# A change to a kernel

A Trainium2 kernel in raw Bass. Each change is traced through the code before it is run; then its result is given, and at the end why.

## The inputs

From the reference program:

~~~python
kernel_name = 'mk_decoder_preln_d1_seqx_r8_6a9439'
~~~

The reference program's inputs, by name, type and shape:

~~~text
x: float32 [4, 256, 128]
ctx_1024: float32 [4, 64, 128]
L0_attn_w_qkv: float32 [128, 384]
L0_attn_ln_w: float32 [128]
L0_attn_w_proj: float32 [128, 128]
L0_xattn_ln_gamma: float32 [128]
L0_xattn_ln_beta: float32 [128]
L0_xattn_w_q: float32 [128, 1024]
L0_xattn_w_kv: float32 [128, 2048]
L0_xattn_w_out: float32 [1024, 128]
L0_xattn_b_out: float32 [128]
L0_xattn_gate: float32 [1]
L0_ffn_router_w: float32 [16, 128]
L0_ffn_bias: float32 [16]
L0_ffn_gate_w: float32 [16, 128, 128]
L0_ffn_up_w: float32 [16, 128, 128]
L0_ffn_down_w: float32 [16, 128, 128]
L0_ffn_sh_gate_w: float32 [128, 256]
L0_ffn_sh_up_w: float32 [128, 256]
L0_ffn_sh_down_w: float32 [256, 128]
~~~

## The kernel

This version passes the check below. Parts that the changes do not touch are left out, as marked.

~~~python
from contextlib import ExitStack
import concourse.bass as bass
from concourse import mybir
F32 = mybir.dt.float32
F32R = mybir.dt.float32r
ALU = mybir.AluOpType
ACT = mybir.ActivationFunctionType
AX = mybir.AxisListType
P = 128
QUAD = 32
def decoder_layer(
    nc: bass.Bass,
# ... lines 13 to 33 left out
):
    B, T, D = x_in.shape
    NT = B * T // P
    TPB = T // P
    LS = 32
    HD = 8
    H1 = D // HD
    NR = 4
    NG = P // LS
    HR = H1 // NR
    VA = HR * (HD + 1)
    CTX = ctx_in.shape[1]
# ... lines 46 to 48 left out
    NPAIR = H2 // 2
    E, _, F = gate_w.shape
    NSH = sh_gate_w.shape[1] // F
    NE = E + NSH
    NGRP = 4
    EPG = E // NGRP
    TOPK = 4
# ... lines 56 to 61 stand in the diff
    assert D == P and F == P and CTX == 64 and HR == 4 and NR * QUAD == P and LS == QUAD
    with ExitStack() as ctx:
        def sb(name, shape, dt=F32):
            return ctx.enter_context(nc.sbuf_tensor(name, shape, dt))
        def sem(name):
            return ctx.enter_context(nc.semaphore(name))
        bank = [ctx.enter_context(nc.psum_tensor(f"bank{i}", [P, 512], F32)) for i in range(4, 8)]
        wide = ctx.enter_context(nc.psum_tensor("wide", [P, 4, 512], F32))
        bank = [wide[:, i, :] for i in range(4)] + [b[:, :] for b in bank]
        wqkv_sb = sb("wqkv_sb", [P, 3 * D])
        wproj_sb = sb("wproj_sb", [P, D])
        wq_sb = sb("wq_sb", [P, INNER])
        wkv_sb = sb("wkv_sb", [P, 2 * INNER])
        wout_sb = sb("wout_sb", [P, NPAIR, D])
        lnw_col = sb("lnw_col", [P, 1])
        gamma_col = sb("gamma_col", [P, 1])
        beta_col = sb("beta_col", [P, 1])
        row = sb("row", [1, D + E + 1])
        rowb = sb("rowb", [P, D + E + 1])
# ... lines 81 to 89 stand in the diff
        headsel = sb("headsel", [P, H1])
        hmask = sb("hmask", [P, HR])
        wq_col = sb("wq_col", [P, 1])
        half = sb("half", [P, 2])
        tgate = sb("tgate", [P, 1])
        bias_out = sb("bias_out", [P, D])
        x = sb("x", [P, NT, D])
        stats = sb("stats", [P, 3, 2, 6])
        mv = sb("mv", [P, 3, NT, 2])
        ve = sb("ve", [P, 3, NT, 1])
        rstd = sb("rstd", [P, 3, NT, 1])
        xn = sb("xn", [P, 3, 2, D])
        xnT = sb("xnT", [P, 2, P])
        sq = sb("sq", [P, 2, D])
# ... lines 104 to 106 left out
        qkn = sb("qkn", [P, 2, 2, D])
        qT = sb("qT", [P, 2, P])
        kbd = sb("kbd", [P, 2, NG, HR, LS])
        vbd = sb("vbd", [P, 3, NG, NR, HR, HD + 1])
        s1 = sb("s1", [P, 2, H1, LS])
        mx1 = sb("mx1", [P, 2, H1])
        p1 = sb("p1", [P, 2, H1 * LS])
        p1T = sb("p1T", [P, NR, P])
        rs1 = sb("rs1", [P, H1])
        yn = sb("yn", [P, H1, HD])
        yT = sb("yT", [P, P])
# ... lines 118 to 124 stand in the diff
        s2 = sb("s2", [P, H2, CTX])
        mx2 = sb("mx2", [P, 2, H2])
        p2 = sb("p2", [P, 3, H2, CTX])
        sum2 = sb("sum2", [P, 2, H2])
        rs2 = sb("rs2", [P, 2, H2])
        p2T = sb("p2T", [P, NPAIR, P])
        xb = sb("xb", [P, 2, D])
        x3T = sb("x3T", [P, 2, P])
        x3hi = sb("x3hi", [P, NT * P], F32R)
        x3lo = sb("x3lo", [P, NT * P], F32R)
        eneg = sb("eneg", [P, NT, E])
        score = sb("score", [P, NT, E])
        biased = sb("biased", [P, NT, E])
        r_a = sb("r_a", [P, NT, E])
        r_b = sb("r_b", [P, NT, E])
        r_c = sb("r_c", [P, NT, E])
        r_p = sb("r_p", [P, NT, NGRP, 2])
        r_q = sb("r_q", [P, NT, NGRP, 2])
        r_g = sb("r_g", [P, 6, NT, NGRP])
        cmp_a = sb("cmp_a", [P, NT, NGRP, NGRP])
        cmp_b = sb("cmp_b", [P, NT, NGRP, NGRP])
        lower = sb("lower", [P, NGRP, NGRP])
# ... lines 147 to 157 stand in the diff
        row_l = sem("row_loaded")
        rw_l = sem("router_loaded")
        ctx_l = sem("ctx_loaded")
        wq_l = sem("wq_loaded")
# ... lines 162 to 171 stand in the diff
        hm_r = sem("hmask_ready")
        rowb_r = sem("rowb_ready")
        tg_r = sem("tgate_ready")
        bo_r = sem("bias_out_ready")
        bn_s = [sem(f"bn{i}") for i in range(3)]
        mv_s = [sem(f"mv{i}") for i in range(3)]
        ve_s = [sem(f"ve{i}") for i in range(3)]
        rstd_s = [sem(f"rstd{i}") for i in range(3)]
        xn_s = [sem(f"xn{i}") for i in range(3)]
        xT_s = [sem(f"xT{i}") for i in range(3)]
# ... lines 182 to 208 left out
        f_copied = sem("fold_copied")
# ... lines 210 to 222 left out
        wsplit_hi = sem("w_hi")
        wsplit_lo = sem("w_lo")
        x3T_s = sem("x3T_copied")
        x3hi_s = sem("x3hi")
        x3lo_s = sem("x3lo")
# ... lines 228 to 231 left out
        route = sem("route_step")
        comb_s = sem("combine_ready")
        h_s = sem("h_done")
        u_s = sem("u_done")
        sil_s = sem("silu_done")
        g_s = sem("act_done")
        y_s = sem("down_done")
        acc_s = sem("accumulated")
        T1, QK, FOLD, PV = bank[4], bank[5], bank[6], bank[7]
# ... lines 241 to 262 stand in the diff
            sp.dma_start(ctx_sb[:, :, :], ctx_in.rearrange("(n c) s d -> (c s) n d", c=2)).then_inc(ctx_l, 16)
            sp.dma_start(lnw_col[:, :], ln_w.rearrange("(p o) -> p o", o=1)).then_inc(small_l, 16)
            sp.dma_start(gamma_col[:, :], gamma.rearrange("(p o) -> p o", o=1)).then_inc(small_l, 16)
            sp.dma_start(beta_col[:, :], beta.rearrange("(p o) -> p o", o=1)).then_inc(small_l, 16)
            sp.dma_start(row[:, 0:D], b_out.rearrange("(o d) -> o d", o=1)).then_inc(row_l, 16)
            sp.dma_start(row[:, D:D + E], router_bias.rearrange("(o d) -> o d", o=1)).then_inc(row_l, 16)
            sp.dma_start(row[:, D + E:D + E + 1], gate.rearrange("(o d) -> o d", o=1)).then_inc(row_l, 16)
            sp.dma_start(wq_sb[:, :], w_q).then_inc(wq_l, 16)
            sp.dma_start(wkv_sb[:, :], w_kv).then_inc(wkv_l, 16)
            sp.dma_start(wproj_sb[:, :], w_proj).then_inc(wproj_l, 16)
            sp.dma_start(wout_sb[:, :, :], w_out.rearrange("(j p) d -> p j d", p=P)).then_inc(wout_l, 16)
# ... lines 274 to 287 stand in the diff
                sp.dma_start(ot[t], x[:, t, :]).then_inc(stored, 16)
# ... lines 289 to 344 stand in the diff
                                   rs2[:, t % 2, :].unsqueeze(2).to_broadcast([P, H2, CTX]),
                                   ALU.mult).then_inc(pn2_s, 1)
            def add_bias(t):
                pool.wait_ge(res1_s, t + 1)
# ... lines 349 to 379 stand in the diff
                    sc.wait_ge(v_s, t - 1)
                sc.copy(xnT[:, t % 2, :], T1[:, 0:P]).then_inc(xnT_s, 1)
            def squares(t):
                sc.wait_ge(qk_s, t + 1)
                for n in range(2):
                    if t >= 1:
                        sc.wait_ge(ss_s, 2 * t)
                    sc.activation(sq[:, n, :], QK[:, n * D:(n + 1) * D], ACT.Square,
                                  accum_out=ss[:, t, n:n + 1]).then_inc(ss_s, 1)
            def scale_qk(t):
# ... lines 390 to 392 left out
                for n in range(2):
                    sc.activation(qkn[:, t % 2, n, :], QK[:, n * D:(n + 1) * D], ACT.Copy,
                                  scale=rqk[:, t, n:n + 1]).then_inc(qkn_s, 1)
# ... lines 396 to 402 stand in the diff
                    qs = slice(QUAD * h, QUAD * (h + 1))
                    sc.copy(vbd[qs, t % 3, :, :, h, 0:HD],
                            T1[qs, VCOL:VCOL + P].rearrange("p (g r d) -> p g r d", g=NG, r=NR)).then_inc(vbd_s, 1)
            def copy_qT(t):
# ... lines 407 to 411 left out
                sc.activation(qT[:, t % 2, :], T1[:, P:2 * P], ACT.Copy, scale=wq_col[:, :]).then_inc(qT_s, 1)
# ... lines 413 to 417 left out
            def copy_p1T(t):
# ... lines 419 to 421 left out
                sc.copy(p1T[:, :, :].rearrange("p r q -> p (r q)"), PV[:, :]).then_inc(p1Tc_s, 1)
            def copy_yT(t):
# ... lines 424 to 426 left out
                sc.copy(yT[:, :], PV[:, 2 * P:3 * P]).then_inc(yT_s, 1)
            def copy_fold(u):
                kind, j = u
                n = unit_no[u]
                sc.wait_ge(f_ready, n + 1)
                if kind == "ctx":
                    sc.copy(ctxT[:, :, :].rearrange("p b s -> p (b s)"), FOLD[:, 0:B * CTX]).then_inc(f_copied, 1)
                elif kind == "wq":
                    sc.activation(wqT[:, 4 * j:4 * j + 4, :].rearrange("p j d -> p (j d)"), FOLD[:, :], ACT.Copy,
# ... lines 436 to 446 stand in the diff
                    sc.copy(qk_fold[:, :, j, :], FOLD[:, :].rearrange("p (b s) -> p b s", b=B)).then_inc(f_copied, 1)
                else:
                    sc.activation(vo_fold[:, j, :, :].rearrange("p b d -> p (b d)"), FOLD[:, :], ACT.Copy,
                                  scale=tgate[:, :]).then_inc(f_copied, 1)
            def copy_xn2T(t):
                sc.wait_ge(xT_s[1], t + 1)
# ... lines 453 to 456 left out
                sc.activation(xn2T[:, t % 2, :], T1[:, 0:P], ACT.Identity, scale=gamma_col[:, :],
# ... lines 458 to 464 left out
            def copy_p2T(t):
                for n in range(2):
# ... lines 467 to 469 left out
                    sc.copy(p2T[:, 4 * n:4 * n + 4, :].rearrange("p j q -> p (j q)"), PT2[n]).then_inc(p2Tc_s, 1)
            def copy_x3T(t):
                sc.wait_ge(xT_s[2], t + 1)
                if t >= 2:
                    sc.wait_ge(x3lo_s, t - 1)
                    sc.wait_ge(lg_s, t - 1)
                sc.copy(x3T[:, t % 2, :], T1[:, P:2 * P]).then_inc(x3T_s, 1)
                sc.wait_ge(x3T_s, t + 1)
                sc.copy(x3hi[:, t * P:(t + 1) * P], x3T[:, t % 2, :]).then_inc(x3hi_s, 1)
# ... lines 479 to 485 stand in the diff
                if 2 <= i < NT + 2:
                    copy_p1T(i - 2)
                if i < NT:
# ... lines 489 to 494 stand in the diff
                for u in us[1:2]:
                    copy_fold(u)
                if i < NT:
# ... lines 498 to 506 left out
                if i == NT:
                    sc.wait_ge(rwT_p, 1)
                    sc.copy(rwT[:, :], T1[:, 3 * P:3 * P + E]).then_inc(rwT_s, 1)
# ... lines 510 to 514 left out
                    copy_x3T(i - NT - 4)
                if NT + 1 <= i < 2 * NT + 1:
# ... lines 517 to 527 stand in the diff
                dve.bn_stats(stats[:, n, t % 2, :], x[:, t, :]).then_inc(bn_s[n], 1)
                dve.wait_ge(bn_s[n], t + 1)
                dve.bn_aggr(mv[:, n, t, :], stats[:, n, t % 2, :]).then_inc(mv_s[n], 1)
            def norm_apply(n, t):
                dve.wait_ge(rstd_s[n], t + 1)
                if t >= 2:
                    dve.wait_ge(xT_s[n], t - 1)
                dve.tensor_scalar(xn[:, n, t % 2, :], x[:, t, :], mv[:, n, t, 0:1], rstd[:, n, t, :],
                                  ALU.subtract, ALU.mult).then_inc(xn_s[n], 1)
# ... lines 537 to 586 left out
            def softmax2_sum(t):
                dve.wait_ge(p2_s, t + 1)
                dve.tensor_reduce(sum2[:, t % 2, :], p2[:, t % 3, :, :], AX.X, ALU.add).then_inc(sum2_s, 1)
# ... lines 590 to 593 left out
            def residual2(t):
                dve.wait_ge(o2_s, t + 1)
                dve.wait_ge(xb_s, t + 1)
                dve.wait_ge(xn_s[1], t + 1)
                dve.tensor_tensor(x[:, t, :], OUT2[:, 0:D], xb[:, t % 2, :], ALU.add).then_inc(res2_s, 1)
            def split_x3(t):
                dve.wait_ge(x3hi_s, t + 1)
                dve.tensor_tensor(x3lo[:, t * P:(t + 1) * P], x3T[:, t % 2, :],
# ... lines 602 to 608 stand in the diff
                    dve.wait_ge(headsel_r, 2)
                    dve.tensor_reduce(hmask[:, :], headsel[:, :].rearrange("p (r h) -> p h r", r=NR), AX.X,
                                      ALU.add).then_inc(hm_r, 1)
                    dve.wait_ge(hm_r, 1)
                    dve.wait_ge(small_l, 48)
                    dve.tensor_scalar(hmask[:, :], hmask[:, :], lnw_col[:, :], None, ALU.mult).then_inc(hm_r, 1)
                    dve.tensor_scalar(wq_col[:, :], lnw_col[:, :], float(HD) ** -0.5, None, ALU.mult).then_inc(hm_r, 1)
# ... lines 616 to 622 left out
                if i + 1 < NT:
                    dve.wait_ge(x_in_s[i + 1], 16)
# ... lines 625 to 637 stand in the diff
                    softmax2_sum(i - NT - 2)
                if NT + 4 <= i < 2 * NT + 4:
# ... lines 640 to 644 left out
            step = [0]
            def then(ins):
# ... lines 647 to 740 stand in the diff
                pe.wait_ge(xn_s[n], t + 1)
                pe.transpose(dst, xn[:, n, t % 2, :], ident[:, :]).then_inc(xT_s[n], 1)
            def project_qkv(t):
# ... lines 744 to 748 left out
                pe.matmul(QK[:, 0:2 * D], xnT[:, t % 2, :], wqkv_sb[:, 0:2 * D], start=True, stop=True).then_inc(qk_s, 1)
            def project_v(t):
                for h in range(HR):
                    wv = wqkv_sb[:, 2 * D:3 * D].rearrange("p (r h d) -> p r h d", r=NR, h=HR)[:, :, h, :]
                    for g in range(NG):
# ... lines 754 to 796 left out
            def fold(u):
# ... lines 798 to 805 left out
                elif kind == "wq":
                    pe.wait_ge(wq_l, 16)
                    for m in range(4):
                        last = pe.transpose(FOLD[:, m * P:(m + 1) * P], wq_sb[:, (4 * j + m) * P:(4 * j + m + 1) * P],
                                            ident[:, :])
                elif kind == "kv":
                    pe.wait_ge(wkv_l, 16)
                    for m in range(2):
                        last = pe.matmul(FOLD[:, m * B * CTX:(m + 1) * B * CTX],
                                         wkv_sb[:, m * INNER + j * P:m * INNER + (j + 1) * P],
                                         ctxT[:, :, :].rearrange("p b s -> p (b s)"), start=True, stop=True)
                elif kind == "A":
                    last = pe.matmul(FOLD[:, :], wqT[:, j, :], k2[:, j % 2, :, :, :].rearrange("p b h s -> p (b h s)"),
                                     start=True, stop=True)
# ... lines 820 to 826 stand in the diff
                b = t // TPB
                pe.wait_ge(xn2T_s, t + 1)
                if t == 0:
                    pe.wait_ge(sm1_s, NT)
                    pe.wait_ge(f_copied, len(units))
                if t >= 2:
                    pe.wait_ge(sub2_s, t - 1)
                fold_b = qk_fold[:, b, :, :].rearrange("p j s -> p (j s)")
                for n in range(2):
                    last = pe.matmul(wide[:, 2 * (t % 2) + n, :], xn2T[:, t % 2, :], fold_b[:, n * 512:(n + 1) * 512],
                                     start=True, stop=True)
                last.then_inc(S2_s, 1)
            def transpose_p2(t):
                pe.wait_ge(pn2_s, t + 1)
                if t == 0:
                    pe.wait_ge(res1_s, NT)
                if t >= 1:
                    pe.wait_ge(p2Tc_s, 2 * t)
                for j in range(NPAIR):
                    last = pe.transpose(PT2[j // 4][:, (j % 4) * P:(j % 4 + 1) * P], p2[:, t % 3, 2 * j:2 * j + 2, :].rearrange("p h k -> p (h k)"),
                                        ident[:, :])
                last.then_inc(p2T_s, 1)
            def output2(t):
# ... lines 850 to 853 left out
                for j in range(NPAIR):
                    last = pe.matmul(OUT2[:, 0:D], p2T[:, j, :], vo_fold[:, j, b, :], start=(j == 0), stop=(j == NPAIR - 1))
                last.then_inc(o2_s, 1)
            def logits(t):
# ... lines 858 to 864 stand in the diff
                        pe.wait_ge(qT_s, i)
                    transpose_xn(0, i, T1[:, 0:P])
# ... lines 867 to 909 left out
                    transpose_xn(2, t, T1[:, P:2 * P])
                if NT + 3 <= i < 2 * NT + 3:
# ... lines 912 to 949 stand in the diff
        "L0_ffn_sh_down_w"]
def kernel(**inputs):
# ... lines 952 to 965 left out
~~~

## The check

Each version is built for the chip and then run in the instruction-level simulator with its race detector on. The run must end, and the outputs must be finite and agree with the reference within bounds. A version can fail by a data race, a semaphore race, a deadlock, NaN or inf, wrong values, a read of memory that it has not written, or a refusal by the build. The simulator fills memory that was never written with NaN and refuses most reads of bytes that still belong to an earlier tile. The race detector takes semaphore waits and drains, with what follows from them, as order. Queue order serves between TensorE's matmuls and transposes, except in the row-tile case below; on another engine it does not order a compute instruction's write after an earlier compute instruction's read, whatever the distance. It also counts as data races, when nothing orders them, two engines on one PSUM bank and 32-partition quadrant, reads included; two matmuls from different row tiles of one tiling mode into one bank and quadrant; and two Pool instructions in which different Q7 cores both read or both write the same 16 partitions, the cores being counted from each operand's start partition. A wait on an engine's compute instruction covers its earlier compute instructions. Most reads of SBUF or PSUM bytes last written under another tensor's name are refused, padding included.

## Change 1, to the kernel above

~~~diff
--- before.py
+++ after.py
@@ -56,6 +56,7 @@
     CHUNK = 512
     NCH = B * T // CHUNK
     TPC = CHUNK // P
+    RING = 4
     LN_EPS = 1e-5
     RMS_EPS = 1e-6
     NEG = -3.0e38
@@ -81,9 +82,9 @@
         rw_sb = sb("rw_sb", [E, D])
         rwT = sb("rwT", [P, E])
         ctx_sb = sb("ctx_sb", [P, 2, D])
-        gu_w = sb("gu_w", [P, 2, NE, F])
-        gu_hi = sb("gu_hi", [P, 2, NE, F], F32R)
-        gu_lo = sb("gu_lo", [P, 2, NE, F], F32R)
+        gu_w = sb("gu_w", [P, RING, 2, F])
+        gu_hi = sb("gu_hi", [P, RING, 2, F], F32R)
+        gu_lo = sb("gu_lo", [P, RING, 2, F], F32R)
         dn_w = sb("dn_w", [P, NE, D])
         ident = sb("ident", [P, P])
         causal = sb("causal", [P, LS])
@@ -118,7 +119,7 @@
         ctxT = sb("ctxT", [P, B, CTX])
         wqT = sb("wqT", [P, NPAIR, D])
         k2 = sb("k2", [P, 2, B, 2, CTX])
-        v2 = sb("v2", [P, 2, B, 2, CTX])
+        v2 = sb("v2", [P, NPAIR, B, 2, CTX])
         qk_fold = sb("qk_fold", [P, B, NPAIR, 2 * CTX])
         vo_fold = sb("vo_fold", [P, NPAIR, B, D])
         xn2T = sb("xn2T", [P, 2, P])
@@ -147,11 +148,12 @@
         top8 = sb("top8", [P, NT, 8])
         need = sb("need", [P, NT])
         wsum = sb("wsum", [P, NT])
-        combine = sb("combine", [P, NT, E])
-        ones_col = sb("ones_col", [P, 1])
-        spare = p2[:, :, :, :].rearrange("p b h k -> p (b h k)")
-        sil = spare[:, 0:2 * CHUNK].rearrange("p (b n) -> p b n", b=2)
-        act = spare[:, 2 * CHUNK:5 * CHUNK].rearrange("p (b n) -> p b n", b=3)
+        combine = sb("combine", [P, NT, NE])
+        zero_col = sb("zero_col", [P, 2])
+        keep = sb("keep", [P, NT, E])
+        nmean = sb("nmean", [P, 3, NT, 1])
+        sil = sb("sil", [P, 2, CHUNK])
+        act = sb("act", [P, 4, CHUNK])
         x_in_s = [sem(f"x_loaded{i}") for i in range(NT)]
         wqkv_l = sem("wqkv_loaded")
         small_l = sem("small_loaded")
@@ -162,10 +164,14 @@
         wkv_l = sem("wkv_loaded")
         wout_l = sem("wout_loaded")
         wproj_l = sem("wproj_loaded")
-        gu_l = [sem(f"gu_loaded{i}") for i in range(3)]
+        gu_l = [sem(f"gu_loaded{i}") for i in range(RING)]
         dn_l = sem("dn_loaded")
         stored = sem("stored")
         zeroed = sem("zeroed")
+        vbd_zero = sem("vbd_zeroed")
+        k2_zero = sem("k2_zeroed")
+        late_r = sem("late_constants")
+        nm_s = [sem(f"nmean{i}") for i in range(3)]
         ident_r = sem("ident_ready")
         const_r = sem("const_ready")
         headsel_r = sem("headsel_ready")
@@ -241,22 +247,29 @@
         VCOL, KCOL = 2 * P, 2 * D
         OUT2 = bank[5]
         PT2 = [bank[6], bank[7]]
-        order = list(range(E, NE)) + list(range(E))
-        chunks = [(e, c) for e in order for c in range(NCH)]
-        NK = len(chunks)
-        units = [("ctx", 0), ("wq", 0), ("wq", 1)]
-        for j in range(NPAIR):
-            units += [("kv", j), ("A", j), ("VW", j)]
+        NK = NE * NCH
+        PEEL = NSH * NCH
+        TURN = RING * NCH
+        TURNS = E // RING
+        units_at = {
+            0: [("ctx", 0), ("wq", 0)], 1: [("wq", 1), ("kv", 0), ("A", 0)], 2: [("kv", 1), ("A", 1)],
+            3: [("kv", 2), ("A", 2)], 4: [("kv", 3), ("A", 3)], 5: [("kv", 4), ("A", 4), ("kv", 5)],
+            6: [("A", 5), ("kv", 6), ("A", 6)], 7: [("kv", 7), ("A", 7)],
+            8: [("VW", 0), ("VW", 1), ("VW", 2)], 9: [("VW", 3), ("VW", 4), ("VW", 5)], 10: [("VW", 6), ("VW", 7)],
+        }
+        units = [u for i in sorted(units_at) for u in units_at[i]]
         unit_no = {u: n for n, u in enumerate(units)}
-        SKEW = 2
-        STEPS = NT + SKEW + 1
-        per_step = -(-len(units) // NT)
+        STEPS = 2 * NT + 4
         def units_of(i):
-            return units[i * per_step:(i + 1) * per_step] if i < NT else []
+            return units_at.get(i, [])
         block = ctx.enter_context(nc.Block())
         @block.sync
         def _(sp):
             xt = x_in.rearrange("b (n p) d -> (b n) p d", p=P)
+            def load_expert(e, slot):
+                ed = bass.ds(e, 1)
+                sp.dma_start(gu_w[:, slot, 0, :], gate_w[ed].rearrange("e d f -> (e d) f")).then_inc(gu_l[slot], 16)
+                sp.dma_start(gu_w[:, slot, 1, :], up_w[ed].rearrange("e d f -> (e d) f")).then_inc(gu_l[slot], 16)
             sp.dma_start(x[:, 0, :], xt[0]).then_inc(x_in_s[0], 16)
             sp.dma_start(wqkv_sb[:, :], w_qkv).then_inc(wqkv_l, 16)
             sp.dma_start(x[:, 1, :], xt[1]).then_inc(x_in_s[1], 16)
@@ -274,14 +287,20 @@
             for t in range(2, NT):
                 sp.dma_start(x[:, t, :], xt[t]).then_inc(x_in_s[t], 16)
             sp.dma_start(rw_sb[:, :], router_w).then_inc(rw_l, 16)
-            sp.dma_start(gu_w[:, 0, E:NE, :], sh_gate_w.rearrange("d (e f) -> d e f", f=F)).then_inc(gu_l[0], 16)
-            sp.dma_start(gu_w[:, 1, E:NE, :], sh_up_w.rearrange("d (e f) -> d e f", f=F)).then_inc(gu_l[0], 16)
-            for n in range(2):
-                es = slice(n * E // 2, (n + 1) * E // 2)
-                sp.dma_start(gu_w[:, 0, es, :], gate_w[es].rearrange("e d f -> d e f")).then_inc(gu_l[n + 1], 16)
-                sp.dma_start(gu_w[:, 1, es, :], up_w[es].rearrange("e d f -> d e f")).then_inc(gu_l[n + 1], 16)
-            sp.dma_start(dn_w[:, E:NE, :], sh_down_w.rearrange("(e f) d -> f e d", f=F)).then_inc(dn_l, 16)
-            sp.dma_start(dn_w[:, 0:E, :], down_w.rearrange("e f d -> f e d")).then_inc(dn_l, 16)
+            for n in range(NSH):
+                sp.dma_start(gu_w[:, n, 0, :], sh_gate_w[:, n * F:(n + 1) * F]).then_inc(gu_l[n], 16)
+                sp.dma_start(gu_w[:, n, 1, :], sh_up_w[:, n * F:(n + 1) * F]).then_inc(gu_l[n], 16)
+            for e in range(RING - NSH):
+                load_expert(e, NSH + e)
+            sp.dma_start(dn_w[:, 0:NSH, :], sh_down_w.rearrange("(e f) d -> f e d", f=F)).then_inc(dn_l, 16)
+            sp.dma_start(dn_w[:, NSH:NE, :], down_w.rearrange("e f d -> f e d")).then_inc(dn_l, 16)
+            with sp.Fori(0, TURNS - 1) as it:
+                for m in range(RING):
+                    sp.wait_ge(wsplit_lo, it * RING + (m + 1))
+                    load_expert(it * RING + (RING - NSH + m), m)
+            for n in range(TURNS * RING, NE):
+                sp.wait_ge(wsplit_lo, n - RING + 1)
+                load_expert(n - NSH, n % RING)
             ot = out.rearrange("b (n p) d -> (b n) p d", p=P)
             for t in range(NT):
                 sp.wait_ge(acc_s, NT * (NE - 1) + t + 1)
@@ -289,56 +308,63 @@
             sp.wait_ge(stored, 16 * NT)
         @block.gpsimd
         def _(pool):
+            def norm_scale(n, t, scale, eps):
+                pool.wait_ge(mv_s[n], t + 1)
+                pool.tensor_scalar(ve[:, n, t, :], mv[:, n, t, 1:2], scale, eps, ALU.mult, ALU.add).then_inc(ve_s[n], 1)
+                pool.wait_ge(ve_s[n], t + 1)
+                pool.tensor_tensor(rstd[:, n, t, :], ve[:, n, t, :], half[:, 0:1], ALU.pow).then_inc(rstd_s[n], 1)
+            def norm_whole(n, t, scale, eps):
+                norm_scale(n, t, scale, eps)
+                pool.tensor_scalar(nmean[:, n, t, :], mv[:, n, t, 0:1], -1.0, 0.0, ALU.mult, ALU.add).then_inc(nm_s[n], 1)
+                pool.wait_ge(rstd_s[n], t + 1)
+                pool.wait_ge(nm_s[n], t + 1)
+                if t >= 2:
+                    pool.wait_ge(xT_s[n], t - 1)
+                pool.tensor_scalar(xn[:, n, t % 2, :], x[:, t, :], nmean[:, n, t, :], rstd[:, n, t, :],
+                                   ALU.add, ALU.mult).then_inc(xn_s[n], 1)
+            pool.memset(half[:, :], -0.5).then_inc(zeroed, 1)
             pool.memset(ident[:, :], 0.0).then_inc(zeroed, 1)
-            pool.memset(half[:, :], -0.5).then_inc(zeroed, 1)
             pool.memset(causal[:, :], 0.0).then_inc(zeroed, 1)
             pool.memset(headsel[:, :], 1.0).then_inc(zeroed, 1)
             pool.memset(lower[:, :, :], 1.0).then_inc(zeroed, 1)
-            pool.memset(vbd[:, :, :, :, :, :], 0.0).then_inc(zeroed, 1)
-            pool.memset(k2[:, :, :, :, :], 0.0).then_inc(zeroed, 1)
-            pool.memset(v2[:, :, :, :, :], 0.0).then_inc(zeroed, 1)
-            pool.memset(ones_col[:, :], 1.0).then_inc(zeroed, 1)
-            pool.wait_ge(zeroed, 9)
+            pool.memset(combine[:, :, 0:NSH], 1.0).then_inc(zeroed, 1)
+            pool.memset(keep[:, :, :], 1.0).then_inc(zeroed, 1)
+            pool.memset(zero_col[:, :], 0.0).then_inc(zeroed, 1)
+            pool.wait_ge(zeroed, 8)
             pool.affine_select(out=ident[:, :], in_=ident[:, :], compare_op=ALU.not_equal, fill=1.0, base=0,
                                pattern=[[-1, P]], channel_multiplier=1).then_inc(ident_r, 1)
-            pool.wait_ge(ident_r, 1)
+            norm_scale(0, 0, 1.0, LN_EPS)
+            pool.affine_select(out=headsel[:, :], in_=headsel[:, :], compare_op=ALU.is_ge, fill=0.0, base=0,
+                               pattern=[[-HD, H1]], channel_multiplier=1).then_inc(headsel_r, 1)
+            pool.wait_ge(headsel_r, 1)
+            pool.affine_select(out=headsel[:, :], in_=headsel[:, :], compare_op=ALU.is_ge, fill=0.0, base=HD - 1,
+                               pattern=[[HD, H1]], channel_multiplier=-1).then_inc(headsel_r, 1)
+            pool.wait_ge(headsel_r, 2)
             for g in range(NG):
                 q = causal[QUAD * g:QUAD * (g + 1), :]
                 pool.affine_select(out=q, in_=q, compare_op=ALU.is_ge, fill=NEG, base=0,
                                    pattern=[[-1, LS]], channel_multiplier=1).then_inc(const_r, 1)
                 pool.wait_ge(const_r, g + 1)
-            for h in range(HR):
-                pool.memset(vbd[QUAD * h:QUAD * (h + 1), :, :, :, h, HD:HD + 1], 1.0).then_inc(const_r, 1)
-                pool.wait_ge(const_r, NG + h + 1)
-            pool.affine_select(out=lower[:, :, :], in_=lower[:, :, :], compare_op=ALU.is_gt, fill=0.0, base=0,
-                               pattern=[[1, NGRP], [-1, NGRP]], channel_multiplier=0).then_inc(const_r, 1)
-            pool.affine_select(out=headsel[:, :], in_=headsel[:, :], compare_op=ALU.is_ge, fill=0.0, base=0,
-                               pattern=[[-HD, H1]], channel_multiplier=1).then_inc(headsel_r, 1)
-            pool.wait_ge(headsel_r, 1)
-            pool.affine_select(out=headsel[:, :], in_=headsel[:, :], compare_op=ALU.is_ge, fill=0.0, base=HD - 1,
-                               pattern=[[HD, H1]], channel_multiplier=-1).then_inc(headsel_r, 1)
-            pool.wait_ge(row_l, 48)
-            pool.partition_broadcast(rowb[:, :], row[:, :], P).then_inc(rowb_r, 1)
-            def rsqrt_var(n, t, scale, eps):
-                pool.wait_ge(mv_s[n], t + 1)
-                pool.tensor_scalar(ve[:, n, t, :], mv[:, n, t, 1:2], scale, eps, ALU.mult, ALU.add).then_inc(ve_s[n], 1)
-                pool.wait_ge(ve_s[n], t + 1)
-                pool.tensor_tensor(rstd[:, n, t, :], ve[:, n, t, :], half[:, 0:1], ALU.pow).then_inc(rstd_s[n], 1)
+            def late_constants():
+                pool.affine_select(out=lower[:, :, :], in_=lower[:, :, :], compare_op=ALU.is_gt, fill=0.0, base=0,
+                                   pattern=[[1, NGRP], [-1, NGRP]], channel_multiplier=0).then_inc(late_r, 1)
+                pool.memset(keep[:, :, 0:1], 0.0).then_inc(late_r, 1)
+                pool.memset(k2[:, :, :, :, :], 0.0).then_inc(k2_zero, 1)
+                pool.memset(v2[:, :, :, :, :], 0.0).then_inc(k2_zero, 1)
+                pool.wait_ge(row_l, 48)
+                pool.partition_broadcast(rowb[:, :], row[:, :], P).then_inc(rowb_r, 1)
             def rms(t):
                 pool.wait_ge(ss_s, 2 * (t + 1))
                 pool.tensor_scalar(ms[:, t, :], ss[:, t, :], 1.0 / D, RMS_EPS, ALU.mult, ALU.add).then_inc(ms_s, 1)
                 pool.wait_ge(ms_s, t + 1)
                 pool.tensor_tensor(rqk[:, t, :], ms[:, t, :], half[:, :], ALU.pow).then_inc(rqk_s, 1)
-            split = [0]
-            def split_weights(n):
-                for e in order[split[0]:split[0] + n]:
-                    part = 0 if e >= E else 1 + e // (E // 2)
-                    pool.wait_ge(gu_l[part], 32)
-                    pool.tensor_copy(gu_hi[:, :, e, :], gu_w[:, :, e, :]).then_inc(wsplit_hi, 1)
-                    pool.wait_ge(wsplit_hi, split[0] + 1)
-                    pool.tensor_tensor(gu_lo[:, :, e, :], gu_w[:, :, e, :], gu_hi[:, :, e, :].bitcast(F32),
-                                       ALU.subtract).then_inc(wsplit_lo, 1)
-                    split[0] += 1
+            def split_weights(n, slot, turn):
+                pool.wait_ge(gu_l[slot], turn * 32 + 32)
+                pool.tensor_tensor(gu_hi[:, slot, :, :], gu_w[:, slot, :, :],
+                                   zero_col[:, :].unsqueeze(2).to_broadcast([P, 2, F]), ALU.add).then_inc(wsplit_hi, 1)
+                pool.wait_ge(wsplit_hi, n + 1)
+                pool.tensor_tensor(gu_lo[:, slot, :, :], gu_w[:, slot, :, :], gu_hi[:, slot, :, :].bitcast(F32),
+                                   ALU.subtract).then_inc(wsplit_lo, 1)
             def norm_p2(t):
                 pool.wait_ge(rs2_s, t + 1)
                 pool.tensor_tensor(p2[:, t % 3, :, :], p2[:, t % 3, :, :],
@@ -349,31 +375,40 @@
                 if t >= 2:
                     pool.wait_ge(res2_s, t - 1)
                 pool.tensor_tensor(xb[:, t % 2, :], x[:, t, :], bias_out[:, :], ALU.add).then_inc(xb_s, 1)
-            rsqrt_var(0, 0, 1.0, LN_EPS)
-            for i in range(2 * STEPS):
+            for i in range(STEPS):
                 if i < NT:
+                    if i == 0:
+                        late_constants()
                     rms(i)
-                if i + 1 < NT:
-                    rsqrt_var(0, i + 1, 1.0, LN_EPS)
-                    if i == 1:
+                    if i == 2:
                         pool.wait_ge(tg_r, 1)
                         pool.tensor_scalar(bias_out[:, :], rowb[:, 0:D], tgate[:, :], None, ALU.mult).then_inc(bo_r, 1)
                         pool.wait_ge(bo_r, 1)
-                if 3 <= i < NT + 3:
-                    split_weights(2)
+                if i + 1 < NT:
+                    norm_scale(0, i + 1, 1.0, LN_EPS)
+                if 3 <= i < 3 + RING:
+                    split_weights(i - 3, i - 3, 0)
+                if NT <= i < 2 * NT:
+                    norm_whole(1, i - NT, 1.0 + LN_EPS, LN_EPS * LN_EPS)
                 if NT + 4 <= i < 2 * NT + 4:
-                    rsqrt_var(2, i - NT - 4, 1.0, LN_EPS)
-                if NT <= i < 2 * NT:
-                    rsqrt_var(1, i - NT, 1.0 + LN_EPS, LN_EPS * LN_EPS)
+                    norm_whole(2, i - NT - 4, 1.0, LN_EPS)
                 if NT + 2 <= i < 2 * NT + 2:
                     norm_p2(i - NT - 2)
                 if NT + 2 <= i < 2 * NT + 2:
                     add_bias(i - NT - 2)
-            split_weights(NE - split[0])
+            with pool.Fori(0, TURNS - 1) as it:
+                for m in range(RING):
+                    n = it * RING + (RING + m)
+                    pool.wait_ge(u_s, it * TURN + NCH * (m + 1))
+                    split_weights(n, m, it + 1)
+            for n in range(TURNS * RING, NE):
+                pool.wait_ge(u_s, NCH * (n - RING + 1))
+                split_weights(n, n % RING, n // RING)
         @block.scalar
         def _(sc):
-            sc.wait_ge(rowb_r, 1)
-            sc.activation(tgate[:, :], rowb[:, D + E:D + E + 1], ACT.Tanh).then_inc(tg_r, 1)
+            def gate_tanh():
+                sc.wait_ge(rowb_r, 1)
+                sc.activation(tgate[:, :], rowb[:, D + E:D + E + 1], ACT.Tanh).then_inc(tg_r, 1)
             def copy_xnT(t):
                 sc.wait_ge(xT_s[0], t + 1)
                 if t >= 2:
@@ -396,7 +431,7 @@
             def copy_v(t):
                 sc.wait_ge(v_s, t + 1)
                 if t == 0:
-                    sc.wait_ge(const_r, NG + HR)
+                    sc.wait_ge(vbd_zero, 1 + HR)
                 if t >= 3:
                     sc.wait_ge(y1_s, t - 2)
                 for h in range(HR):
@@ -436,11 +471,11 @@
                                   scale=float(DH) ** -0.5).then_inc(f_copied, 1)
                 elif kind == "kv":
                     if j == 0:
-                        sc.wait_ge(zeroed, 9)
+                        sc.wait_ge(k2_zero, 2)
                     for m, dst in enumerate((k2, v2)):
                         for h in range(2):
                             hs = slice(DH * h, DH * (h + 1))
-                            last = sc.copy(dst[hs, j % 2, :, h, :],
+                            last = sc.copy(dst[hs, j % 2 if m == 0 else j, :, h, :],
                                            FOLD[hs, m * B * CTX:(m + 1) * B * CTX].rearrange("p (b s) -> p b s", b=B))
                     last.then_inc(f_copied, 1)
                 elif kind == "A":
@@ -479,7 +514,7 @@
             def exp_logits(t):
                 sc.wait_ge(lg_s, t + 1)
                 sc.activation(eneg[:, t, :], T1[:, 2 * P:2 * P + E], ACT.Exp, scale=-1.0).then_inc(eneg_s, 1)
-            for i in range(2 * STEPS):
+            for i in range(STEPS):
                 us = units_of(i)
                 if i < NT:
                     copy_xnT(i)
@@ -489,6 +524,8 @@
                     squares(i)
                 for u in us[0:1]:
                     copy_fold(u)
+                if i == 1:
+                    gate_tanh()
                 if i < NT:
                     copy_v(i)
                     scale_qk(i)
@@ -517,11 +554,16 @@
                     exp2(i - NT - 1)
                 if NT + 4 <= i < 2 * NT + 4:
                     exp_logits(i - NT - 4)
-            for k, (e, c) in enumerate(chunks):
+            def silu(k, j):
                 sc.wait_ge(h_s, k + 1)
-                if k >= 2:
+                if j >= 2:
                     sc.wait_ge(g_s, k - 1)
-                sc.activation(sil[:, k % 2, :], bank[k % 2], ACT.Silu).then_inc(sil_s, 1)
+                sc.activation(sil[:, j % 2, :], bank[j % 2], ACT.Silu).then_inc(sil_s, 1)
+            for k in range(PEEL):
+                silu(k, k)
+            with sc.Fori(0, TURNS) as it:
+                for j in range(PEEL, PEEL + TURN):
+                    silu(it * TURN + j, j)
         @block.vector
         def _(dve):
             def norm_stats(n, t):
@@ -602,7 +644,11 @@
                                   x3hi[:, t * P:(t + 1) * P].bitcast(F32), ALU.subtract).then_inc(x3lo_s, 1)
             dve.wait_ge(x_in_s[0], 16)
             norm_stats(0, 0)
-            for i in range(2 * STEPS):
+            dve.memset(vbd[:, :, :, :, :, :], 0.0).then_inc(vbd_zero, 1)
+            dve.wait_ge(vbd_zero, 1)
+            for h in range(HR):
+                dve.memset(vbd[QUAD * h:QUAD * (h + 1), :, :, :, h, HD:HD + 1], 1.0).then_inc(vbd_zero, 1)
+            for i in range(STEPS):
                 if i < NT:
                     norm_apply(0, i)
                 if i == 0:
@@ -625,13 +671,9 @@
                     norm_stats(0, i + 1)
                 if 2 <= i < NT + 2:
                     residual1(i - 2)
-                if NT <= i < 2 * NT:
-                    norm_apply(1, i - NT)
                 if NT - 1 <= i < 2 * NT - 1:
                     dve.wait_ge(res1_s, i - NT + 2)
                     norm_stats(1, i - NT + 1)
-                if NT + 4 <= i < 2 * NT + 4:
-                    norm_apply(2, i - NT - 4)
                 if NT + 1 <= i < 2 * NT + 1:
                     softmax2_max(i - NT - 1)
                 if NT + 2 <= i < 2 * NT + 2:
@@ -647,94 +689,101 @@
                 step[0] += 1
                 ins.then_inc(route, 1)
                 dve.wait_ge(route, step[0])
-            def routing():
-                ev, gv = [P, NT, E], [P, NT, NGRP]
+            ev = [P, NT, E]
+            gg = [P, NT, NGRP, NGRP]
+            gmax, gmin, lmax, gs, rank, gsel = (r_g[:, n, :, :] for n in range(6))
+            by_group = "p t (g a) -> p t g a"
+            def group_scores():
                 dve.wait_ge(eneg_s, NT)
+                dve.wait_ge(late_r, 2)
                 then(dve.tensor_scalar(r_a[:, :, :], eneg[:, :, :], 1.0, None, ALU.add))
                 then(dve.reciprocal(score[:, :, :], r_a[:, :, :]))
                 then(dve.tensor_tensor(biased[:, :, :], score[:, :, :],
                                        rowb[:, D:D + E].unsqueeze(1).to_broadcast(ev), ALU.add))
-                quad = biased[:, :, :].rearrange("p t (g a b) -> p t g a b", g=NGRP, a=2)
-                v_hi = r_p[:, :, :, :]
-                v_lo = r_q[:, :, :, :]
                 pairs = biased[:, :, :].rearrange("p t (g a b) -> p (t g) a b", g=NGRP, a=2)
-                hi3 = r_p[:, :, :, :].rearrange("p t g a -> p (t g) a")
-                lo3 = r_q[:, :, :, :].rearrange("p t g a -> p (t g) a")
-                then(dve.tensor_tensor(hi3, pairs[:, :, :, 0], pairs[:, :, :, 1], ALU.max))
-                then(dve.tensor_tensor(lo3, pairs[:, :, :, 0], pairs[:, :, :, 1], ALU.min))
-                gmax, gmin, lmax, gs, rank, gsel = (r_g[:, n, :, :] for n in range(6))
-                then(dve.tensor_tensor(gmax, r_p[:, :, :, 0], r_p[:, :, :, 1], ALU.max))
-                then(dve.tensor_tensor(gmin, r_p[:, :, :, 0], r_p[:, :, :, 1], ALU.min))
+                hi = r_p[:, :, :, :].rearrange("p t g a -> p (t g) a")
+                lo = r_q[:, :, :, :].rearrange("p t g a -> p (t g) a")
+                dve.tensor_tensor(hi, pairs[:, :, :, 0], pairs[:, :, :, 1], ALU.max).then_inc(route, 1)
+                step[0] += 1
+                then(dve.tensor_tensor(lo, pairs[:, :, :, 0], pairs[:, :, :, 1], ALU.min))
+                dve.tensor_tensor(gmax, r_p[:, :, :, 0], r_p[:, :, :, 1], ALU.max).then_inc(route, 1)
+                dve.tensor_tensor(gmin, r_p[:, :, :, 0], r_p[:, :, :, 1], ALU.min).then_inc(route, 1)
+                step[0] += 2
                 then(dve.tensor_tensor(lmax, r_q[:, :, :, 0], r_q[:, :, :, 1], ALU.max))
                 then(dve.tensor_tensor(lmax, lmax, gmin, ALU.max))
                 then(dve.tensor_tensor(gs, gmax, lmax, ALU.add))
-                gg = [P, NT, NGRP, NGRP]
+            def choose_groups():
                 other = gs.unsqueeze(2).to_broadcast(gg)
                 own = gs.unsqueeze(3).to_broadcast(gg)
+                dve.tensor_tensor(cmp_b[:, :, :, :], other, own, ALU.is_gt).then_inc(route, 1)
+                step[0] += 1
                 then(dve.tensor_tensor(cmp_a[:, :, :, :], other, own, ALU.is_equal))
                 then(dve.tensor_tensor(cmp_a[:, :, :, :], cmp_a[:, :, :, :],
                                        lower[:, :, :].unsqueeze(1).to_broadcast(gg), ALU.mult))
-                then(dve.tensor_tensor(cmp_b[:, :, :, :], other, own, ALU.is_gt))
                 then(dve.tensor_tensor(cmp_a[:, :, :, :], cmp_a[:, :, :, :], cmp_b[:, :, :, :], ALU.add))
                 then(dve.tensor_reduce(rank, cmp_a[:, :, :, :], AX.X, ALU.add))
                 then(dve.tensor_scalar(gsel, rank, 1.5, None, ALU.is_lt))
                 gsel_e = gsel.unsqueeze(3).to_broadcast([P, NT, NGRP, EPG])
-                by_group = "p t (g a) -> p t g a"
-                then(dve.tensor_tensor(r_a[:, :, :].rearrange(by_group, g=NGRP),
-                                       biased[:, :, :].rearrange(by_group, g=NGRP), gsel_e, ALU.mult))
+                masked = r_a[:, :, :].rearrange(by_group, g=NGRP)
+                then(dve.tensor_tensor(masked, biased[:, :, :].rearrange(by_group, g=NGRP), gsel_e, ALU.mult))
                 then(dve.tensor_scalar(gsel, gsel, -1.0, None, ALU.add))
-                then(dve.tensor_tensor(r_a[:, :, :].rearrange(by_group, g=NGRP),
-                                       r_a[:, :, :].rearrange(by_group, g=NGRP), gsel_e, ALU.add))
+                then(dve.tensor_tensor(masked, masked, gsel_e, ALU.add))
+            def choose_experts():
                 for t in range(NT):
-                    last = dve.max(top8[:, t, :], r_a[:, t, :])
-                then(last)
+                    dve.max(top8[:, t, :], r_a[:, t, :]).then_inc(route, 1)
+                step[0] += NT
+                dve.wait_ge(route, step[0])
                 least = top8[:, :, TOPK - 1:TOPK].to_broadcast(ev)
-                then(dve.tensor_tensor(r_b[:, :, :], r_a[:, :, :], least, ALU.is_gt))
-                then(dve.tensor_reduce(need[:, :], r_b[:, :, :], AX.X, ALU.add))
-                then(dve.tensor_scalar(need[:, :], need[:, :], -1.0, TOPK + 0.5, ALU.mult, ALU.add))
-                then(dve.tensor_tensor(r_a[:, :, :], r_a[:, :, :], least, ALU.is_equal))
-                src, dst = r_a, r_c
-                then(dve.tensor_copy(biased[:, :, :], r_a[:, :, :]))
-                n = 1
-                while n < E:
-                    dve.tensor_copy(dst[:, :, 0:n], src[:, :, 0:n]).then_inc(route, 1)
-                    step[0] += 1
-                    then(dve.tensor_tensor(dst[:, :, n:E], src[:, :, n:E], src[:, :, 0:E - n], ALU.add))
-                    src, dst = dst, src
-                    n *= 2
-                then(dve.tensor_tensor(dst[:, :, :], src[:, :, :], need[:, :].unsqueeze(2).to_broadcast(ev), ALU.is_lt))
-                then(dve.tensor_tensor(dst[:, :, :], dst[:, :, :], biased[:, :, :], ALU.mult))
-                then(dve.tensor_tensor(r_b[:, :, :], r_b[:, :, :], dst[:, :, :], ALU.add))
+                dve.tensor_tensor(r_b[:, :, :], r_a[:, :, :], least, ALU.is_gt).then_inc(route, 1)
+                step[0] += 1
+                then(dve.tensor_tensor(biased[:, :, :], r_a[:, :, :], least, ALU.is_equal))
+                dve.tensor_reduce(need[:, :], r_b[:, :, :], AX.X, ALU.add).then_inc(route, 1)
+                step[0] += 1
+                then(dve.tensor_tensor_scan(r_c[:, :, :].rearrange("p t e -> p (t e)"),
+                                            keep[:, :, :].rearrange("p t e -> p (t e)"),
+                                            biased[:, :, :].rearrange("p t e -> p (t e)"), 0.0, ALU.mult, ALU.add))
+                then(dve.tensor_tensor(r_c[:, :, :], r_c[:, :, :], need[:, :].unsqueeze(2).to_broadcast(ev), ALU.add))
+            def expert_weights():
+                then(dve.tensor_scalar(r_c[:, :, :], r_c[:, :, :], TOPK + 0.5, None, ALU.is_lt))
+                then(dve.tensor_tensor(r_c[:, :, :], r_c[:, :, :], biased[:, :, :], ALU.mult))
+                then(dve.tensor_tensor(r_b[:, :, :], r_b[:, :, :], r_c[:, :, :], ALU.add))
                 then(dve.tensor_tensor(r_b[:, :, :], r_b[:, :, :], score[:, :, :], ALU.mult))
                 then(dve.tensor_reduce(wsum[:, :], r_b[:, :, :], AX.X, ALU.add))
                 then(dve.tensor_scalar(wsum[:, :], wsum[:, :], 1e-20, None, ALU.add))
                 then(dve.reciprocal(wsum[:, :], wsum[:, :]))
                 then(dve.tensor_scalar(wsum[:, :], wsum[:, :], 2.5, None, ALU.mult))
-                dve.tensor_tensor(combine[:, :, :], r_b[:, :, :], wsum[:, :].unsqueeze(2).to_broadcast(ev),
+                dve.tensor_tensor(combine[:, :, NSH:NE], r_b[:, :, :], wsum[:, :].unsqueeze(2).to_broadcast(ev),
                                   ALU.mult).then_inc(comb_s, 1)
-                dve.wait_ge(comb_s, 1)
-            def multiply(k):
+            def multiply(k, j):
                 dve.wait_ge(sil_s, k + 1)
                 dve.wait_ge(u_s, k + 1)
-                if k >= 3:
-                    dve.wait_ge(y_s, k - 2)
-                dve.tensor_tensor(act[:, k % 3, :], sil[:, k % 2, :], bank[2 + k % 2], ALU.mult).then_inc(g_s, 1)
-            def accumulate(k):
-                e, c = chunks[k]
+                if j >= 4:
+                    dve.wait_ge(y_s, k - 3)
+                dve.tensor_tensor(act[:, j % 4, :], sil[:, j % 2, :], bank[2 + j % 2], ALU.mult).then_inc(g_s, 1)
+            def accumulate(k, j, n):
+                c = j % NCH
                 dve.wait_ge(y_s, k + 1)
-                if k >= NCH:
-                    dve.wait_ge(acc_s, TPC * (k - NCH + 1))
-                for n in range(TPC):
-                    t = c * TPC + n
-                    w = combine[:, t, e:e + 1] if e < E else ones_col[:, :]
-                    dve.scalar_tensor_tensor(out=x[:, t, :], in0=bank[4 + k % 2][:, n * D:(n + 1) * D], scalar=w,
-                                             in1=x[:, t, :], op0=ALU.mult, op1=ALU.add).then_inc(acc_s, 1)
-            routing()
-            for k in range(NK + 2):
-                if k < NK:
-                    multiply(k)
+                if j >= NCH:
+                    dve.wait_ge(acc_s, k * TPC - (NCH - 1) * TPC)
+                for m in range(TPC):
+                    t = c * TPC + m
+                    dve.scalar_tensor_tensor(out=x[:, t, :], in0=bank[4 + j % 2][:, m * D:(m + 1) * D],
+                                             scalar=combine[:, t, bass.ds(n, 1)], in1=x[:, t, :],
+                                             op0=ALU.mult, op1=ALU.add).then_inc(acc_s, 1)
+            parts = (group_scores, choose_groups, choose_experts, expert_weights)
+            dve.wait_ge(zeroed, 8)
+            for k in range(PEEL):
+                multiply(k, k)
                 if k >= 2:
-                    accumulate(k - 2)
+                    accumulate(k - 2, k - 2, (k - 2) // NCH)
+                parts[k]()
+            dve.wait_ge(comb_s, 1)
+            with dve.Fori(0, TURNS) as it:
+                for j in range(PEEL, PEEL + TURN):
+                    multiply(it * TURN + j, j)
+                    accumulate(it * TURN + (j - 2), j - 2, it * RING + (j - 2) // NCH)
+            for k in range(NK - 2, NK):
+                accumulate(k, k, k // NCH)
         @block.tensor
         def _(pe):
             def transpose_xn(n, t, dst):
@@ -820,7 +869,7 @@
                 else:
                     pe.wait_ge(wout_l, 16)
                     for b in range(B):
-                        last = pe.matmul(FOLD[:, b * D:(b + 1) * D], v2[:, j % 2, b, :, :].rearrange("p h s -> p (h s)"),
+                        last = pe.matmul(FOLD[:, b * D:(b + 1) * D], v2[:, j, b, :, :].rearrange("p h s -> p (h s)"),
                                          wout_sb[:, j, :], start=True, stop=True)
                 last.then_inc(f_ready, 1)
             def scores2(t):
@@ -858,7 +907,7 @@
                 pe.wait_ge(x3T_s, t + 1)
                 pe.matmul(T1[:, 2 * P:2 * P + E], x3T[:, t % 2, :], rwT[:, :], start=True, stop=True).then_inc(lg_s, 1)
             pe.wait_ge(ident_r, 1)
-            for i in range(2 * STEPS):
+            for i in range(STEPS):
                 us = units_of(i)
                 if i < NT:
                     if i >= 1:
@@ -912,38 +961,43 @@
                     output2(i - NT - 3)
                 if NT + 4 <= i < 2 * NT + 4:
                     logits(i - NT - 4)
-            def gate_up(k):
-                e, c = chunks[k]
-                pe.wait_ge(wsplit_lo, order.index(e) + 1)
-                pe.wait_ge(wsplit_hi, order.index(e) + 1)
-                pe.wait_ge(x3lo_s, TPC * (c + 1))
-                if k == 0:
+            def gate_up(k, j, n):
+                c = j % NCH
+                slot = (j // NCH) % RING
+                pe.wait_ge(wsplit_lo, n + 1)
+                if j < NCH:
+                    pe.wait_ge(x3lo_s, TPC * (c + 1))
+                if j == 0:
                     pe.wait_ge(sub2_s, NT)
-                if k >= 2:
+                if j >= 2:
                     pe.wait_ge(g_s, k - 1)
                 cols = slice(c * CHUNK, (c + 1) * CHUNK)
-                for m, (dst, done) in enumerate(((bank[k % 2], h_s), (bank[2 + k % 2], u_s))):
-                    pe.matmul(dst, gu_lo[:, m, e, :], x3hi[:, cols], start=True, stop=False)
-                    pe.matmul(dst, gu_hi[:, m, e, :], x3lo[:, cols], start=False, stop=False)
-                    pe.matmul(dst, gu_hi[:, m, e, :], x3hi[:, cols], start=False, stop=True).then_inc(done, 1)
-            def down(k):
-                e, c = chunks[k]
+                for m, (dst, done) in enumerate(((bank[j % 2], h_s), (bank[2 + j % 2], u_s))):
+                    pe.matmul(dst, gu_lo[:, slot, m, :], x3hi[:, cols], start=True, stop=False)
+                    pe.matmul(dst, gu_hi[:, slot, m, :], x3lo[:, cols], start=False, stop=False)
+                    pe.matmul(dst, gu_hi[:, slot, m, :], x3hi[:, cols], start=False, stop=True).then_inc(done, 1)
+            def down(k, j, n):
                 pe.wait_ge(g_s, k + 1)
-                if k == 0:
+                if j == 0:
                     pe.wait_ge(dn_l, 32)
                     pe.wait_ge(eneg_s, NT)
                     pe.wait_ge(res2_s, NT)
+                if j >= 2:
+                    pe.wait_ge(acc_s, k * TPC - TPC)
+                for m in range(TPC):
+                    last = pe.matmul(bank[4 + j % 2][:, m * D:(m + 1) * D], act[:, j % 4, m * P:(m + 1) * P],
+                                     dn_w[:, bass.ds(n, 1), :].rearrange("p o d -> p (o d)"), start=True, stop=True)
+                last.then_inc(y_s, 1)
+            for k in range(PEEL):
+                gate_up(k, k, k // NCH)
                 if k >= 2:
-                    pe.wait_ge(acc_s, TPC * (k - 1))
-                for n in range(TPC):
-                    last = pe.matmul(bank[4 + k % 2][:, n * D:(n + 1) * D], act[:, k % 3, n * P:(n + 1) * P],
-                                     dn_w[:, e, :], start=True, stop=True)
-                last.then_inc(y_s, 1)
-            for k in range(NK + 2):
-                if k < NK:
-                    gate_up(k)
-                if k >= 2:
-                    down(k - 2)
+                    down(k - 2, k - 2, (k - 2) // NCH)
+            with pe.Fori(0, TURNS) as it:
+                for j in range(PEEL, PEEL + TURN):
+                    gate_up(it * TURN + j, j, it * RING + j // NCH)
+                    down(it * TURN + (j - 2), j - 2, it * RING + (j - 2) // NCH)
+            for k in range(NK - 2, NK):
+                down(k, k, k // NCH)
 _INS = ["x", "ctx_1024", "L0_attn_w_qkv", "L0_attn_ln_w", "L0_attn_w_proj", "L0_xattn_ln_gamma", "L0_xattn_ln_beta",
         "L0_xattn_w_q", "L0_xattn_w_kv", "L0_xattn_w_out", "L0_xattn_b_out", "L0_xattn_gate", "L0_ffn_router_w",
         "L0_ffn_bias", "L0_ffn_gate_w", "L0_ffn_up_w", "L0_ffn_down_w", "L0_ffn_sh_gate_w", "L0_ffn_sh_up_w",
~~~

### Trace

1. The hunks in diff order.
 - `RING = 4` is added. `gu_w`, `gu_hi` and `gu_lo` shrink to four slots, and `v2` grows to `NPAIR` slots.
 - `combine` grows to `NE` columns. `zero_col`, `keep` and `nmean` are new, and `sil` and `act` become their own tensors.
 - `gu_l` has one semaphore per slot. `vbd_zero`, `k2_zero`, `late_r` and `nm_s` are new.
 - `units` is now built from the dictionary `units_at` with keys 0 to 10, and `STEPS = 2 * NT + 4`.
 - SP gains the ring loads.
 - Pool gets reordered constants, `norm_whole`, a ring split and a `Fori`.
 - ACT runs `gate_tanh` at step 1 and `silu` in a `Fori`.
 - DVE memsets `vbd`, routes in four parts, and has rolled `multiply` and `accumulate`.
 - PE reads `v2[:, j]`, and `gate_up` and `down` are rolled.

2. Shapes. The "A" unit writes `FOLD[:, :]` (512 columns) from `B * 2 * CTX` columns with CTX = 64, so B = 4. `fold_b` is used as two halves of 512, so NPAIR = 8. `pairs` indexes b = 0 and 1 under g = 4, a = 2, so E = 16 and TURNS = 4. `parts[k]()` over `range(PEEL)` needs all four parts, so NSH * NCH = 4. With NCH = NT/4 that leaves NT = 8, NSH = 2 or NT = 16, NSH = 1. The old Pool code split 2 experts on each of NT steps and then `NE - split[0]` more. With NT = 8 this is 16 + 2 = 18 = NE. With NT = 16 the trailing call would be empty. The old guard `if i < NT else []` is also dropped, as keys 8, 9 and 10 past NT = 8 would need. NT = 8 fits best.

3. Ring loads, NSH = 2. Slots 0 and 1 take the shared experts, and slots 2 and 3 take experts 0 and 1. The `Fori` runs it = 0..2 and loads expert `4*it + 2 + m`: 2..5, then 6..9, then 10..13. The tail n = 16, 17 loads experts 14, 15 into slots 0, 1. The waits are `wsplit_lo` at 1..4, at 5..8, and so on, each being the split that last read that slot. `gu_l[slot]` reaches 32 * (turn + 1) with no second pair in flight. This closes.

4. Splits. n = 4 waits `u_s >= NCH` = 2, which is both chunks of n = 0. n = 17 waits 2 * 14 = 28, which is both chunks of n = 13. `u_s` sits on the last gate/up matmul, so readers of `gu_hi` and `gu_lo` are finished. PE waits `wsplit_lo >= n + 1`, and that covers the earlier `wsplit_hi` instruction. `zero_col` is written before `zeroed` 8. Closed.

5. Pool start. The causal `affine_select` calls start at partitions 0, 32, 64 and 96, so the Q7 core mapping differs from the surrounding full-height instructions. `wait_ge(headsel_r, 2)` stands before the first of them, and `const_r` after each. The Trainium skill's GPSIMD page says consecutive Pool instructions do not synchronise the cores, and here the waits do. `const_r` now ends at 4, and the printed waiter moved to `vbd_zero` 5. Other waiters, if any, are left out.

6. Routing. `hi`/`lo`, `gmax`/`gmin` and `cmp_b`/`cmp_a` each raise `route` without a wait on the first, and the following `then` waits for the sum. The scan multiplies by `keep`, zero at expert 0 of each t, so counts restart per token tile. `need` holds the strict count, and the sum is compared with 4.5. The result fits the former rule. `late_r` 2 orders `lower` and `keep`.

7. Rolled FFN. At k = 4, `multiply` waits `y_s >= 1`, and `act` slot 0 was read by `down(0)`. `accumulate(2)` waits `acc_s >= 4`, which is chunk 0 complete. `down(2)` waits `acc_s >= 4`, so bank 4 has been read. In turn 1, j = 4 means k = 12, and the slot parities repeat because TURN = 8. The tail handles k = 34 and 35 out of NK = 36. This holds.

8. `norm_whole` reads `x[:, t]`. `residual2` waits `xn_s[1]` and `xb_s` before it writes. `nmean` and `rstd` have waits before use, and both are [P,1] SBUF operands. Closed.

9. Fold units. The counts per key are 2, 3, 2, 2, 2, 3, 3, 2, 3, 3 and 2, so `len(units)` = 27. k2 slot j % 2: A j precedes kv j+2 in the list, so reuse is ordered. `v2` has a slot per j, so the late VW units are safe. When must the last units be ready? `scores2` has, at t == 0, `pe.wait_ge(f_copied, len(units))`, so 27.

10. ("VW", 6) and ("VW", 7) are units 25 and 26, and they belong to step 10 on PE and ACT. On ACT the loop runs `exp2(i - NT - 1)` from i = NT + 1 = 9, so `exp2(0)` comes in ACT step 9. It needs the scores that `scores2(0)` writes. ACT's copies of units 25 and 26 stand in step 10, behind it. At that point `f_copied` can be at most 25.

11. Could another engine raise `f_copied`? Only `copy_fold` does, on ACT. So `scores2(0)` waits for 27, ACT waits for `S2_s` 1 before it can copy the last two, and PE cannot pass either. The wait body of `exp2` is left out, but its input exists only after `scores2`. The old list ended at step 6 (four units on each step), before this point. The cycle is therefore new, and it holds wherever `scores2(0)` stands in the PE loop.

12. Had NT been 16, `exp2(0)` would come at step 17 and all 27 copies could be done by then. The printed ACT loop copies `us[0:1]` and `us[1:2]`, and whatever copies a third unit is left out. That reading leaves room for a pass.

13. Ring, routing and FFN counts all close. The one fault found is the wait for all 27 fold copies ahead of the step that produces the last two. With NT = 8 it is certain on every schedule and precedes the FFN. The forecast is a hang in the second attention phase. The remaining doubt is the value of NT.

Verdict before the run: it deadlocks (chance of passing: 30 in 100).

### Result

The version deadlocked.

~~~text
DeadlockException: Deadlock detected!
simulate(): machine quiescent with 16 timeline(s) still parked — deadlock:
  Core 0: PE waits for ACT, ACT waits for PE.
  The program has branches, so an instruction said to be still to come may never run.
  Core 0: PE is stuck at I-2537 (Matmult, kernel.py:885): fold_copied (Sem182) is 22 and must be >= 27. ACT I-820 (Activation, kernel.py:484) would add 1, but comes 2 instructions after I-817, where ACT is stuck; 4 more instructions would add to it.
  Core 0: ACT is stuck at I-817 (EventSemaphore, just before kernel.py:457): p1_transposed (Sem172) is 7 and must be >= 8. PE I-2544 (Matmult, kernel.py:827) would add 1, but comes 6 instructions after I-2537, where PE is stuck.
  Core 0: PL is stuck at I-293 (TensorScalarPtr, kernel.py:313): mv1 (Sem141) is 2 and must be >= 3. DVE I-1261 (BNStatsAggregate, kernel.py:572) would add 1, but comes 6 instructions after I-1251, where DVE is stuck; 5 more instructions would add to it.
  Core 0: SP is stuck at I-3138 (FusedRegOps, just before kernel.py:271): w_
~~~

## Trying a fix

Steps 9 to 11 found it: `scores2(0)` needs `fold_copied` 27, and 22 is the `units_at` total for keys 0 to 8. ACT parks earlier than `exp2`: `p1_transposed` 7 of 8 puts it at `copy_p1T(7)`, step 9, before the five remaining VW copies.

~~~diff
--- before.py
+++ after.py
@@ -254,7 +254,7 @@
         units_at = {
             0: [("ctx", 0), ("wq", 0)], 1: [("wq", 1), ("kv", 0), ("A", 0)], 2: [("kv", 1), ("A", 1)],
-            3: [("kv", 2), ("A", 2)], 4: [("kv", 3), ("A", 3)], 5: [("kv", 4), ("A", 4), ("kv", 5)],
-            6: [("A", 5), ("kv", 6), ("A", 6)], 7: [("kv", 7), ("A", 7)],
-            8: [("VW", 0), ("VW", 1), ("VW", 2)], 9: [("VW", 3), ("VW", 4), ("VW", 5)], 10: [("VW", 6), ("VW", 7)],
+            3: [("kv", 2), ("A", 2)], 4: [("kv", 3), ("A", 3), ("VW", 0)], 5: [("kv", 4), ("A", 4), ("kv", 5)],
+            6: [("A", 5), ("kv", 6), ("A", 6)], 7: [("kv", 7), ("A", 7), ("VW", 1)],
+            8: [("VW", 2), ("VW", 3), ("VW", 4)], 9: [("VW", 5), ("VW", 6), ("VW", 7)],
         }
         units = [u for i in sorted(units_at) for u in units_at[i]]
@@ -878,5 +878,5 @@
                 if t == 0:
                     pe.wait_ge(sm1_s, NT)
-                    pe.wait_ge(f_copied, len(units))
+                    pe.wait_ge(f_copied, unit_no[("A", NPAIR - 1)] + 1)
                 if t >= 2:
                     pe.wait_ge(sub2_s, t - 1)
@@ -889,4 +889,5 @@
                 pe.wait_ge(pn2_s, t + 1)
                 if t == 0:
+                    pe.wait_ge(f_copied, len(units))
                     pe.wait_ge(res1_s, NT)
                 if t >= 1:
~~~

`scores2` reads only `qk_fold`, complete at count 20 in step 7. The wait for 27 moves to `transpose_p2(0)`, which reuses the FOLD bank as `PT2[0]` and precedes `output2(0)`, the reader of `vo_fold`. Ending the folds in step 9 keeps them likely ahead of that transpose, whose call is left out. No step exceeds three units. The left-out fold waits and the rolled loops on PE, ACT, DVE and Pool, which the run had not yet reached, remain the risk. Chance of passing: 75 in 100.

The patched version passed the check.

The run confirms that the folds end in time and shows no second fault in the rolled loops; the patched version was not run on a chip. The patch cures the fault. Repacking takes the VW units out of their late placement in steps 8 to 10 and puts them in step 4 and steps 7 to 9; it rests on a guess about the left-out call of `transpose_p2`, and no run tested it alone. "reads only `qk_fold`" is loose in the forecast: the matmul also takes `xn2T[:, t % 2, :]`. That ACT's wait belongs to `copy_p1T(7)` is likely, its body being left out.

## Why change 1 failed

Each engine's stream is in order, so a wait cannot be met by what stands behind it. On PE the eighth p1 transpose (I-2544) stands behind `scores2(0)`, which waits for 27 fold copies. On ACT the last five copies stand behind the wait for that transpose, so neither engine can go on. Before the change, four units went on each step and the list ended in step 6, so the same wait was met. The Trainium skill's hang page lists unsatisfiable semaphore waits as a cause of hangs, so a chip would hang too (not run).

The trace in hindsight. The verdict was right, and steps 9 to 11 reached the cause. Step 11 names a return wait that the run did not reach: "ACT waits for `S2_s` 1 before it can copy the last two". ACT stopped earlier, with five copies missing. The return edge rested on left-out bodies. Step 12's doubt about NT = 16 is settled by the message: PE already stands in `scores2(0)` with seven p1 transposes done, and no instruction after I-2544 is listed that would add to `p1_transposed`, so the eighth is the last. Step 2 also left out NT = 4 with NSH = 4, which its equation allows; the wait for 8 p1 transposes rules it out. The trace named no second fault, and the patched version showed none.

To carry over. When work items are moved to later steps of a schedule, recount every wait on their total. Check that the other engine can finish them before it needs anything issued after that wait.
